# A change to a kernel

A Trainium2 kernel in raw Bass. Each change is traced through the code before it is run; then its result is given, and at the end why.

## The inputs

The reference program's inputs, by name, type and shape:

~~~text
x: float32 [8, 256, 512]
ctx_2048: float32 [8, 256, 512]
mask_1x1xSxS2_fc1: float32 [1, 1, 256, 256]
mask_Bx1xSxS2_ff1: float32 [8, 1, 256, 256]
L0_xattn_Wq: float32 [256, 256]
L0_xattn_Wk: float32 [256, 256]
L0_xattn_Wv: float32 [256, 256]
L0_xattn_Wo: float32 [256, 256]
L0_xattn_ln_q_g: float32 [256]
L0_xattn_ln_q_b: float32 [256]
L0_xattn_ln_kv_g: float32 [256]
L0_xattn_ln_kv_b: float32 [256]
L0_xattn_ffn_ln_g: float32 [256]
L0_xattn_ffn_ln_b: float32 [256]
L0_xattn_W1: float32 [256, 512]
L0_xattn_b1: float32 [512]
L0_xattn_W2: float32 [512, 256]
L0_xattn_b2: float32 [256]
L1_xattn_ln1_s: float32 [512]
L1_xattn_ln1_b: float32 [512]
L1_xattn_w_qkv: float32 [512, 1536]
L1_xattn_b_qkv: float32 [1536]
L1_xattn_w_ao: float32 [512, 512]
L1_xattn_b_ao: float32 [512]
L1_xattn_ln2_s: float32 [512]
L1_xattn_ln2_b: float32 [512]
L1_xattn_w_q: float32 [512, 512]
L1_xattn_b_q: float32 [512]
L1_xattn_w_kv: float32 [512, 1024]
L1_xattn_b_kv: float32 [1024]
L1_xattn_w_co: float32 [512, 512]
L1_xattn_b_co: float32 [512]
L1_xattn_ln3_s: float32 [512]
L1_xattn_ln3_b: float32 [512]
L1_xattn_w1: float32 [512, 2048]
L1_xattn_b1: float32 [2048]
L1_xattn_w2: float32 [2048, 512]
L1_xattn_b2: float32 [512]
~~~

## The kernel

This version passes the check below. Parts that the changes do not touch are left out, as marked.

~~~python
from contextlib import ExitStack
import concourse.bass as bass
from concourse import mybir
F32 = mybir.dt.float32
F32R = mybir.dt.float32r
BF16 = mybir.dt.bfloat16
ALU = mybir.AluOpType
ACT = mybir.ActivationFunctionType
AX_X = mybir.AxisListType.X
P = 128
BANK = 512
EPS = 1e-5
HEADS = 16
class Signal:
    def __init__(self, ctx, nc, name, per, unit=1):
        self.sem = ctx.enter_context(nc.semaphore(name))
        self.per = per
        self.unit = unit
    def at(self, b, n):
        return b * (self.per * self.unit) + n * self.unit
class Banks:
    def __init__(self, ctx, nc, name, n, read, **order):
        self.n = n
        self.tile = ctx.enter_context(nc.psum_tensor(name, [P, n, BANK], F32))
        self.read = read
        self.order = order
    def bank(self, section, use):
        return self.tile[:, self.order[section].index(use) % self.n, :]
    def claim(self, eng, section, use, b, late=False):
        at = self.order[section].index(use)
        if late and section == "steady":
            b = b + 1
        if at >= self.n:
            signal, n, is_late = self.read[self.order[section][at - self.n]]
            batch = b - 1 if is_late and section == "steady" else b
            eng.wait_ge(signal.sem, signal.at(batch, n))
        elif section != "first":
            k = at % self.n
            batch = b - 1 if section == "steady" else b
            if section == "steady":
                for i, u in list(enumerate(self.order["first"]))[::-1]:
                    if i % self.n == k:
                        signal, n, _ = self.read[u]
                        eng.wait_ge(signal.sem, signal.at(0, n))
                        break
            signal, n, is_late = [self.read[u] for i, u in enumerate(self.order["steady"]) if i % self.n == k][-1]
            eng.wait_ge(signal.sem, signal.at(batch, 0 if is_late else n))
        return self.bank(section, use)
def rowwise(v, tiles):
    return v.rearrange("(t p) -> p t", t=tiles)
def first_layer(nc, sems, x, ctx_in, pos, ident_in, W, hid, scratch_q, scratch_k, scratch_m):
    B, C, T = x.shape
    CT = C // P
    TT = T // P
    DH = C // HEADS
# ... lines 56 to 58 left out
    GROUP = P // 32
    NG = HEADS // GROUP
    RING = GROUP + 1
    Q_PARTS = (0, 0, 1, 1, 0, 2)
    K_PARTS = (0, 1, 0, 1, 2, 0)
    ROWS = len(Q_PARTS) * DH
    ROWS_M = ROWS + 3
    with ExitStack() as ctx:
        def sb(name, shape, dt=F32):
            return ctx.enter_context(nc.sbuf_tensor("a_" + name, shape, dt))
        def sig(name, per, unit=1):
            return Signal(sems, nc, "a_" + name, per, unit)
# ... lines 71 to 97 left out
        pt = sb("pt", [P, RING, TT, T])
        ctxr = sb("ctxr", [P, 2, T])
        rsum = sb("rsum", [P, NG, TT, GROUP])
# ... lines 101 to 140 left out
        pv_done = sig("pv_done", NG)
# ... lines 142 to 154 left out
        front = [("tok", s, u) for s in range(2) for u in range(2)]
# ... lines 156 to 161 left out
        late = tail1 + tail2 + tail3
        read = {("m",): (m_rest, 1)}
# ... lines 164 to 172 left out
        read = {u: (*r, u in late) for u, r in read.items()}
        banks = Banks(ctx, nc, "a_d", 3, read, first=front + front2 + attn,
                      steady=front + tail1 + front2 + tail2 + tail3 + attn, last=late)
        score = ctx.enter_context(nc.psum_tensor("a_score", [P, 2, 2, BANK], F32))
        ctxp = ctx.enter_context(nc.psum_tensor("a_ctxp", [P, BANK], F32))
# ... lines 178 to 180 left out
        def _(sp):
# ... lines 182 to 194 left out
            def steps(b, fetch):
# ... lines 196 to 204 left out
                for s, (st, scr, order) in enumerate(((qst, scratch_q, Q_PARTS), (kst, scratch_k, K_PARTS))):
                    sp.wait_ge(parts_out[s].sem, parts_out[s].at(b, 3))
                    for c, part in enumerate(order):
                        sp.dma_start(st[c * DH:(c + 1) * DH, :, :],
                                     scr[b, part].rearrange("(h d) n -> d h n", d=DH)).then_inc(stacked.sem, 16)
# ... lines 210 to 229 left out
        def _(pool):
# ... lines 231 to 247 left out
            def front(b):
# ... lines 249 to 258 left out
        def _(pe_):
# ... lines 260 to 279 left out
            def front_b(sec, b):
                turn_to_channels(sec, b, 0, tokn[0])
                turn_to_channels(sec, b, 1, tokn[1])
                for s, (name, w, src) in enumerate((("q", wq, qnT), ("k", wk, kvnT))):
                    pe_.wait_ge(chan_done[s].sem, chan_done[s].at(b, CT))
                    for m in range(CT):
                        bank = banks.claim(pe_, sec, (name, m), b)
                        for k in range(CT):
                            mm = nc.tensor.matmul(bank, w[:, k, m * P:(m + 1) * P], src[:, k, :],
                                                  start=(k == 0), stop=(k == CT - 1))
                        mm.then_inc(qk_filled.sem, 1)
                for u in range(2):
                    bank = banks.claim(pe_, sec, ("v", u), b)
                    for t in range(2):
                        at = (2 * u + t) * P
                        for k in range(CT):
                            mm = nc.tensor.matmul(bank[:, t * C:(t + 1) * C], kvnT[:, k, at:at + P], wv[:, k, :],
                                                  start=(k == 0), stop=(k == CT - 1))
                    mm.then_inc(v_filled.sem, 1)
            def row_maxima(b, h):
                if h == 0:
                    pe_.wait_ge(stacked.sem, stacked.at(b, 2 * len(Q_PARTS)))
                for p in range(2):
# ... lines 303 to 306 left out
                    for j in range(2):
                        q = (2 * p + j) * P
                        mm = nc.tensor.matmul(score[:, p, j, :], qst[0:ROWS, h, q:q + P], kst[0:ROWS, h, :],
                                              start=True, stop=True)
                    mm.then_inc(score_filled.sem, 1)
# ... lines 312 to 317 left out
            def shifted_scores(b, h):
                if h == 0:
                    pe_.wait_ge(m_in.sem, m_in.at(b, 1))
                for p in range(2):
                    if h:
                        pe_.wait_ge(exp_done.sem, exp_done.at(b, 2 * h + p - 1))
                    for j in range(2):
                        k = (2 * p + j) * P
                        mm = nc.tensor.matmul(score[:, p, j, :], kst[0:ROWS_M, h, k:k + P], qst[0:ROWS_M, h, :],
                                              start=True, stop=True)
                    mm.then_inc(score_filled.sem, 1)
            def weigh_values(b, g):
# ... lines 330 to 333 left out
                for k in range(TT):
                    for j in range(GROUP):
                        h = GROUP * g + j
                        mm = nc.tensor.matmul(ctxp[32 * j:32 * j + 32, :], vaug[:, k, h, :], pt[:, h % RING, k, :],
                                              start=(k == 0), stop=(k == TT - 1), tile_position=(0, 32 * j))
                mm.then_inc(pv_done.sem, 1)
# ... lines 340 to 354 left out
            def tail_a(sec, b):
# ... lines 356 to 363 left out
                for m in range(CT):
                    bank = banks.claim(pe_, sec, ("y", m), b, late=True)
                    for k in range(CT):
                        mm = nc.tensor.matmul(bank, wo[:, k, m * P:(m + 1) * P], ctxT[:, k, :],
                                              start=(k == 0), stop=(k == CT - 1))
                    mm.then_inc(y_filled.sem, 1)
# ... lines 370 to 373 left out
            def tail_c(sec, b, m):
                if m < FT:
# ... lines 376 to 378 left out
                    for k in range(CT):
                        mm = nc.tensor.matmul(bank, w1[:, k, m * P:(m + 1) * P], hT[:, k, :],
                                              start=(k == 0), stop=(k == CT - 1))
                    mm.then_inc(f1_filled.sem, 1)
                else:
# ... lines 384 to 387 left out
                    for k in range(FT):
                        mm = nc.tensor.matmul(bank, w2[:, k, m * P:(m + 1) * P], gT[:, k, :],
                                              start=(k == 0), stop=(k == FT - 1))
                    mm.then_inc(f2_filled.sem, 1)
# ... lines 392 to 398 left out
            with pe_.Fori(0, B - 1) as i:
# ... lines 400 to 407 left out
                attention("steady", i + 1)
# ... lines 409 to 413 left out
        def _(act):
            def to_channels(sec, b, s, dst):
                for c in range(CT):
                    act.wait_ge(chan_filled[s].sem, chan_filled[s].at(b, c + 1))
                    nc.scalar.activation(dst[:, c, :], banks.bank(sec, ("chan", s, c)), ACT.Identity,
                                         bias=shifts[:, s, c:c + 1], scale=gains[:, s, c:c + 1]).then_inc(chan_done[s].sem, 1)
            def front_b(sec, b):
# ... lines 421 to 432 left out
                act.wait_ge(pv_done.sem, pv_done.at(b, 0))
                for u in range(2):
                    act.wait_ge(v_filled.sem, v_filled.at(b, u + 1))
                    nc.scalar.activation(vaug[:, 2 * u:2 * u + 2, :, 0:DH],
                                         banks.bank(sec, ("v", u)).rearrange("p (t h d) -> p t h d", t=2, d=DH),
                                         ACT.Copy).then_inc(v_done.sem, 1)
            def attention(sec, b):
# ... lines 440 to 443 left out
                for h in range(HEADS):
                    act.wait_ge(pv_done.sem, pv_done.at(b, 0 if h < RING else (h - RING) // GROUP + 1))
                    for p in range(2):
                        act.wait_ge(score_filled.sem, score_filled.at(b, 2 * HEADS + 2 * h + p + 1))
                        nc.scalar.activation(pt[:, h % RING, 2 * p:2 * p + 2, :], score[:, p, :, :], ACT.Exp,
# ... lines 449 to 457 left out
            def tail_c(sec, b):
                act.wait_ge(f2_filled.sem, f2_filled.at(b, 0))
                for m in range(FT):
                    act.wait_ge(f1_filled.sem, f1_filled.at(b, m + 1))
                    nc.scalar.activation(gT[:, m, :], banks.bank(sec, ("f1", m)), ACT.Gelu,
                                         bias=b1[:, m:m + 1]).then_inc(g_done.sem, 1)
# ... lines 464 to 467 left out
            with act.Fori(0, B - 1) as i:
                tail_a("steady", i)
                front_b("steady", i + 1)
                tail_b("steady", i)
                tail_c("steady", i)
                attention("steady", i + 1)
# ... lines 474 to 477 left out
        def _(dve):
            def normalise(sec, b, s):
# ... lines 480 to 484 left out
                nc.vector.drain()
                for t in range(TT):
                    last = nc.vector.bn_aggr(mv[:, s, t, :], stats[:, s, t, :])
                nc.vector.drain()
# ... lines 489 to 517 left out
            def divide_context(sec, b, g):
                dve.wait_ge(ctx_filled.sem, ctx_filled.at(b, g + 1))
                bank = banks.bank(sec, ("ctx", g)).rearrange("p (t j c) -> p t j c", t=TT, c=32)
                nc.vector.reciprocal(rsum[:, g, :, :], bank[:, :, :, DH]).then_inc(ctx_sum.sem, 1)
# ... lines 522 to 524 left out
                out = ctxt[:, :, g * GROUP * DH:(g + 1) * GROUP * DH].rearrange("p t (j d) -> p t j d", d=DH)
                nc.vector.tensor_tensor(out, bank[:, :, :, 0:DH],
                                        rsum[:, g, :, :].unsqueeze(3).broadcast_to([P, TT, GROUP, DH]),
                                        ALU.mult).then_inc(ctx_tok.sem, 1)
            def attention(sec, b):
# ... lines 530 to 536 left out
                for g in range(NG):
                    dve.wait_ge(pv_done.sem, pv_done.at(b, g + 1))
                    dve.wait_ge(ctx_filled.sem, ctx_filled.at(b, max(g - 1, 0)))
                    nc.vector.tensor_copy(ctxr[:, g % 2, :], ctxp[:]).then_inc(ctx_raw.sem, 1)
# ... lines 541 to 561 left out
            nc.vector.memset(vaug[:, :, :, DH:DH + 1], 1.0).then_inc(consts.sem, 1)
# ... lines 563 to 568 left out
            with dve.Fori(0, B - 1) as i:
                front_a("steady", i + 1)
                tail_a("steady", i)
                front_b("steady", i + 1)
                tail_b("steady", i)
                for h in range(HEADS):
                    row_maximum(i + 1, h)
                    if h in (HEADS - 4, HEADS - 2):
                        tail_c("steady", i, (h - HEADS + 4) // 2)
                attention("steady", i + 1)
# ... lines 579 to 582 left out
def attention_layer(nc, sems, hid, enc_in, masks, ident_in, W, mid_out, scratch):
    B, S, D = hid.shape
    KT = D // P
    TT = S // P
    DH = D // HEADS
    SCALE = float(DH) ** -0.5
# ... lines 589 to 592 left out
    ROWS = len(Q_PARTS) * DH
    HH = HEADS // 2
    G = 4
    NU = HEADS // G * TT
    SELF, CROSS = 0, 1
    def unit(u):
        half, rest = divmod(u, NU // 2)
        tile, four = divmod(rest, HH // G)
        return half, tile, four
    with ExitStack() as ctx:
        def sb(name, shape, dt=F32):
            return ctx.enter_context(nc.sbuf_tensor("b_" + name, shape, dt))
        def sig(name, per, unit=1):
            return Signal(sems, nc, "b_" + name, per, unit)
        wqkv = sb("wqkv", [P, KT, 3 * D])
        wkv = sb("wkv", [P, KT, 2 * D])
        wq2 = sb("wq2", [P, KT, D])
        wout = [sb(f"wout{a}", [P, KT, D]) for a in range(2)]
# ... lines 611 to 616 left out
        bout = [sb(f"bout{a}", [P, D]) for a in range(2)]
        ident = sb("ident", [P, P])
        half = sb("half", [P, 1])
        mask = [sb(f"mask{a}", [P, TT, S]) for a in range(2)]
        minus = [sb(f"minus{a}", [P, TT, S]) for a in range(2)]
        xt = sb("xt", [P, TT, D])
        x1 = sb("x1", [P, TT, D])
        xn = sb("xn", [P, TT, D])
        enc = sb("enc", [P, TT, D])
        lnT = sb("lnT", [P, KT, S])
        encT = sb("encT", [P, KT, S])
        stats = sb("stats", [P, 2, TT, 6])
        mv = sb("mv", [P, 2, TT, 2])
        vare = sb("vare", [P, 2, TT])
        rstd = sb("rstd", [P, 2, TT])
        full = sb("full", [P, KT, S])
        parts = sb("parts", [P, 2, KT, S], F32R)
        qst = sb("qst", [ROWS, 2, HH, S], F32R)
        kst = sb("kst", [ROWS, 2, HH, S], F32R)
        val = [sb(f"val{a}", [P, TT, D]) for a in range(2)]
# ... lines 637 to 646 stand in the diff
        enc_load = sig("enc_load", 1, 16)
        mask_in = sig("mask_in", 1, 16)
        set_up = sig("set_up", 1)
        minus_half = sig("minus_half", 1)
        minus_done = sig("minus_done", 1)
        x_biased = [sig(f"x_biased{a}", 1) for a in range(2)]
        var_done = [sig(f"var_done{a}", 1) for a in range(2)]
        rstd_done = [sig(f"rstd_done{a}", 1) for a in range(2)]
# ... lines 655 to 666 left out
        k_parts = [sig(f"k_parts{a}", 1) for a in range(2)]
        q_out = [sig(f"q_out{a}", 2, 16) for a in range(2)]
        k_out = [sig(f"k_out{a}", 2, 16) for a in range(2)]
        stacked = [[sig(f"stacked{a}{h}", 2 * len(Q_PARTS), 16) for h in range(2)] for a in range(2)]
        score_filled = [sig(f"score_filled{a}", NU) for a in range(2)]
        masked = [sig(f"masked{a}", NU) for a in range(2)]
        max_done = [sig(f"max_done{a}", NU) for a in range(2)]
        exp_done = [sig(f"exp_done{a}", NU) for a in range(2)]
# ... lines 675 to 683 stand in the diff
        x_out = sig("x_out", 1, 16)
        front = [("turn", 0, u) for u in range(2)] + [("q", 0, u) for u in range(2)]
        front += [("k", 0, u) for u in range(2)] + [("v", 0, t_) for t_ in range(TT)]
        encode = [("enc", u) for u in range(2)]
        encode += [("k", 1, u) for u in range(2)] + [("v", 1, t_) for t_ in range(TT)]
# ... lines 689 to 695 stand in the diff
        order_last = late
        order_steady = before + front + attend_uses(1) + output_uses(1)
        read = {("enc", u): (enc_done, u + 1) for u in range(2)}
        for a in range(2):
            read |= {("turn", a, u): (ln_done[a], 2 * u + 2) for u in range(2)}
            read |= {("q", a, u): (q_full[a], 2 * u + 2) for u in range(2)}
# ... lines 702 to 713 stand in the diff
        def _(sp):
            def load(dst, src, columns=False):
                sp.dma_start(dst, src, allow_slow_non_contiguous=columns).then_inc(weights_in.sem, 16)
            def tokens(v):
                return v.rearrange("(t p) n -> p t n", p=P)
            sp.dma_start(xt[:], tokens(hid[0])).then_inc(x_in.sem, 16)
            load(ident[:], ident_in)
# ... lines 721 to 728 left out
            for a, n in enumerate(("b_ao", "b_co")):
                load(bout[a][:], W[n].rearrange("(a n) -> a n", a=1).broadcast_to([P, D]))
# ... lines 731 to 733 left out
            def put(a, b, which):
                ready, out = (q_parts, q_out) if which == 0 else (k_parts, k_out)
                sp.wait_ge(ready[a].sem, ready[a].at(b, 1))
                for part in range(2):
                    sp.dma_start(scratch[a][which][b, part].rearrange("(k p) n -> p k n", p=P),
                                 parts[:, part].bitcast(F32)).then_inc(out[a].sem, 16)
            def stack(a, b, h, kinds=(0, 1), first=False):
                if a == SELF:
                    if not first:
                        sp.wait_ge(score_filled[CROSS].sem, score_filled[CROSS].at(b - 1, (h + 1) * NU // 2))
                else:
                    sp.wait_ge(score_filled[SELF].sem, score_filled[SELF].at(b, (h + 1) * NU // 2))
                for which, (out, st, order) in enumerate(((q_out, qst, Q_PARTS), (k_out, kst, K_PARTS))):
                    if which not in kinds:
                        continue
                    sp.wait_ge(out[a].sem, out[a].at(b, 2))
                    for c, part in enumerate(order):
                        sp.dma_start(st[c * DH:(c + 1) * DH, h, :, :].bitcast(F32),
                                     scratch[a][which][b, part, h * HH * DH:(h + 1) * HH * DH, :].rearrange(
                                         "(h d) n -> d h n", d=DH)).then_inc(stacked[a][h].sem, 16)
            def front_puts(b):
                put(SELF, b, 0)
                put(SELF, b, 1)
            def late_steps(b, more):
# ... lines 758 to 760 left out
                put(CROSS, b, 1)
# ... lines 762 to 764 left out
                stack(CROSS, b, 0, (1,))
                stack(CROSS, b, 1, (1,))
                put(CROSS, b, 0)
                stack(CROSS, b, 0, (0,))
                stack(CROSS, b, 1, (0,))
                if more:
                    front_puts(b + 1)
                    stack(SELF, b + 1, 0)
                    stack(SELF, b + 1, 1)
                    sp.wait_ge(max_done[CROSS].sem, max_done[CROSS].at(b, NU))
# ... lines 775 to 778 left out
            stack(SELF, 0, 0, first=True)
            stack(SELF, 0, 1, first=True)
# ... lines 781 to 785 left out
        def _(pool):
# ... lines 787 to 789 left out
            def rsqrt(b, a):
                pool.wait_ge(var_done[a].sem, var_done[a].at(b, 1))
                nc.gpsimd.tensor_tensor(rstd[:, a, :], vare[:, a, :], half[:].broadcast_to([P, TT]),
                                        ALU.pow).then_inc(rstd_done[a].sem, 1)
            def add_bias(b, a, x):
                pool.wait_ge(xn_done[a].sem, xn_done[a].at(b, 1))
                nc.gpsimd.tensor_tensor(x[:], x[:], bout[a][:].unsqueeze(1).broadcast_to([P, TT, D]),
# ... lines 797 to 807 left out
        def _(pe):
            def turn(sec, b, use, src, filled):
                for u in range(2):
                    bank = banks.claim(pe, sec, use + (u,), b, late=use != ("turn", 0))
                    for j in range(2):
                        for t_ in range(TT):
                            k = 2 * u + j
                            last = nc.tensor.transpose(bank[:, (j * TT + t_) * P:(j * TT + t_ + 1) * P],
                                                       src[:, t_, k * P:(k + 1) * P], ident[:])
                    last.then_inc(filled.sem, 1)
            def project(sec, b, use, w, col, src, filled, is_late):
                for u in range(2):
                    bank = banks.claim(pe, sec, use + (u,), b, late=is_late)
                    for j in range(2):
                        m = col + (2 * u + j) * P
                        for k in range(KT):
                            mm = nc.tensor.matmul(bank[:, j * S:(j + 1) * S], w[:, k, m:m + P], src[:, k, :],
                                                  start=(k == 0), stop=(k == KT - 1))
                    mm.then_inc(filled.sem, 1)
            def by_token(sec, b, use, w, col, src, filled, is_late):
                for t_ in range(TT):
                    bank = banks.claim(pe, sec, use + (t_,), b, late=is_late)
                    for k in range(KT):
                        mm = nc.tensor.matmul(bank, src[:, k, t_ * P:(t_ + 1) * P], w[:, k, col:col + D],
                                              start=(k == 0), stop=(k == KT - 1))
                    mm.then_inc(filled.sem, 1)
            def front_turn(sec, b):
                pe.wait_ge(xn_done[0].sem, xn_done[0].at(b, 1))
                turn(sec, b, ("turn", 0), xn, turn_filled[0])
            def front_project(sec, b):
                pe.wait_ge(ln_done[0].sem, ln_done[0].at(b, KT))
                project(sec, b, ("q", 0), wqkv, 0, lnT, q_filled[0], False)
                project(sec, b, ("k", 0), wqkv, D, lnT, k_filled[0], False)
            def front_values(sec, b):
                by_token(sec, b, ("v", 0), wqkv, 2 * D, lnT, v_filled[0], False)
            def encode(sec, b):
                pe.wait_ge(enc_load.sem, enc_load.at(b, 1))
                turn(sec, b, ("enc",), enc, enc_filled)
                pe.wait_ge(enc_done.sem, enc_done.at(b, 2))
                project(sec, b, ("k", 1), wkv, 0, encT, k_filled[1], True)
                by_token(sec, b, ("v", 1), wkv, D, encT, v_filled[1], True)
            def scores(b, a, u, first=False):
                h, q, four = unit(u)
                if u % (NU // 2) == 0:
# ... lines 852 to 854 left out
                elif a == CROSS:
                    pe.wait_ge(masked[SELF].sem, masked[SELF].at(b, NU - 1 + u))
                elif not first:
                    pe.wait_ge(masked[CROSS].sem, masked[CROSS].at(b - 1, NU - 1 + u))
                for j in range(G):
                    hh = four * G + j
                    mm = nc.tensor.matmul(score[:, u % 2, j // 2, (j % 2) * S:(j % 2 + 1) * S],
                                          qst[:, h, hh, q * P:(q + 1) * P], kst[:, h, hh, :],
                                          start=True, stop=True)
                mm.then_inc(score_filled[a].sem, 1)
            def attend(sec, b, a):
                def turn_probs(u):
                    pe.wait_ge(exp_done[a].sem, exp_done[a].at(b, u + 1))
                    for k in range(TT):
                        bank = banks.claim(pe, sec, ("pt", a, u, k), b, late=True)
                        for j in range(G):
                            last = nc.tensor.transpose(bank[:, j * P:(j + 1) * P], pr[:, u % 2, j, k * P:(k + 1) * P], ident[:])
                        last.then_inc(pt_filled[a].sem, 1)
                def weigh(u):
                    h, q, four = unit(u)
# ... lines 875 to 893 stand in the diff
                        scores(b, a, u + 2)
                    turn_probs(u)
                    if u:
# ... lines 897 to 904 stand in the diff
                pe.wait_ge(xn_done[1].sem, xn_done[1].at(b, 1))
                turn(sec, b, ("turn", 1), xn, turn_filled[1])
                pe.wait_ge(ln_done[1].sem, ln_done[1].at(b, KT))
                project(sec, b, ("q", 1), wq2, 0, lnT, q_filled[1], True)
            pe.wait_ge(weights_in.sem, 16 * WEIGHTS)
            front_turn("first", 0)
            front_project("first", 0)
            front_values("first", 0)
            scores(0, SELF, 0, first=True)
            scores(0, SELF, 1, first=True)
            def late_steps(sec, b, more):
                attend(sec, b, SELF)
                output(sec, b, SELF)
# ... lines 918 to 922 left out
                scores(b, CROSS, 0)
                scores(b, CROSS, 1)
                if more:
                    front_values(sec, b + 1)
                attend(sec, b, CROSS)
                if more:
                    scores(b + 1, SELF, 0)
                    scores(b + 1, SELF, 1)
                output(sec, b, CROSS)
            with pe.Fori(0, B - 1) as i:
                late_steps("steady", i, True)
            late_steps("last", B - 1, False)
        @block.scalar
        def _(act):
            def turned(sec, b, a):
                for k in range(KT):
                    act.wait_ge(turn_filled[a].sem, turn_filled[a].at(b, k // 2 + 1))
                    bank = banks.bank(sec, ("turn", a, k // 2))
                    nc.scalar.activation(lnT[:, k, :], bank[:, (k % 2) * S:(k % 2 + 1) * S], ACT.Identity,
                                         bias=shifts[:, a, k:k + 1], scale=gains[:, a, k:k + 1]).then_inc(ln_done[a].sem, 1)
            def biased(sec, b, use, a, filled, done, bias, scale):
                for k in range(KT):
                    act.wait_ge(filled[a].sem, filled[a].at(b, k // 2 + 1))
                    bank = banks.bank(sec, (use, a, k // 2))
                    nc.scalar.activation(full[:, k, :], bank[:, (k % 2) * S:(k % 2 + 1) * S], ACT.Identity,
                                         bias=bias[:, k:k + 1], scale=scale).then_inc(done[a].sem, 1)
            def front(sec, b, first):
# ... lines 950 to 957 left out
            def values(sec, b, a):
                for t_ in range(TT):
                    act.wait_ge(v_filled[a].sem, v_filled[a].at(b, t_ + 1))
                    nc.scalar.activation(val[a][:, t_, :], banks.bank(sec, ("v", a, t_)), ACT.Copy).then_inc(v_done[a].sem, 1)
            def encode(sec, b):
# ... lines 963 to 967 left out
                biased(sec, b, "k", 1, k_filled, k_full, bkv[:, 0:KT], 1.0)
                values(sec, b, 1)
            def exponentials(b, a, u, first=False):
                act.wait_ge(max_done[a].sem, max_done[a].at(b, u + 1))
                if u >= 2:
                    act.wait_ge(pt_filled[a].sem, pt_filled[a].at(b, (u - 1) * TT))
                elif a == CROSS:
# ... lines 975 to 988 stand in the diff
                    for k in range(TT):
                        act.wait_ge(pt_filled[a].sem, pt_filled[a].at(b, u * TT + k + 1))
                        if k == 0:
                            if u >= 2:
                                act.wait_ge(pv_done[a].sem, pv_done[a].at(b, u - 1))
                        nc.scalar.activation(pt[:, u % 2, k, :], banks.bank(sec, ("pt", a, u, k)), ACT.Copy).then_inc(pt_done[a].sem, 1)
                exponentials(b, a, 1)
                for u in range(NU):
                    keep(u)
                    if u + 2 < NU:
                        exponentials(b, a, u + 2)
# ... lines 1000 to 1009 stand in the diff
                biased(sec, b, "q", 1, q_filled, q_full, bqs[:, 1, :], SCALE)
            act.wait_ge(weights_in.sem, 16 * WEIGHTS)
            act.wait_ge(set_up.sem, 2)
            front("first", 0, True)
            values("first", 0, 0)
            exponentials(0, SELF, 0, first=True)
            def late_steps(sec, b, more):
                attend(sec, b, SELF)
                output(sec, b, SELF)
                encode(sec, b)
                second(sec, b)
                if more:
                    front(sec, b + 1, False)
                exponentials(b, CROSS, 0)
                if more:
                    values(sec, b + 1, 0)
                attend(sec, b, CROSS)
                if more:
                    exponentials(b + 1, SELF, 0)
                output(sec, b, CROSS)
            with act.Fori(0, B - 1) as i:
                late_steps("steady", i, True)
            late_steps("last", B - 1, False)
        @block.vector
        def _(dve):
            def normalise(b, a, x):
                for t_ in range(TT):
                    nc.vector.bn_stats(stats[:, a, t_, :], x[:, t_, :])
                nc.vector.drain()
                for t_ in range(TT):
                    last = nc.vector.bn_aggr(mv[:, a, t_, :], stats[:, a, t_, :])
                nc.vector.drain()
                nc.vector.tensor_scalar(vare[:, a, :], mv[:, a, :, 1], EPS, None, ALU.add).then_inc(var_done[a].sem, 1)
            def apply(b, a, x):
                dve.wait_ge(rstd_done[a].sem, rstd_done[a].at(b, 1))
                for t_ in range(TT):
                    last = nc.vector.tensor_scalar(xn[:, t_, :], x[:, t_, :], mv[:, a, t_, 0:1], rstd[:, a, t_:t_ + 1],
                                                   ALU.subtract, ALU.mult)
                last.then_inc(xn_done[a].sem, 1)
            def split(b, full_done, ready, out, out_count):
# ... lines 1050 to 1053 left out
                nc.vector.drain()
# ... lines 1055 to 1070 left out
            def soften(b, a, u, first=False):
                h, q, four = unit(u)
# ... lines 1073 to 1075 left out
                elif a == CROSS:
                    dve.wait_ge(exp_done[SELF].sem, exp_done[SELF].at(b, NU - 1 + u))
                elif not first:
                    dve.wait_ge(exp_done[CROSS].sem, exp_done[CROSS].at(b - 1, NU - 1 + u))
                nc.vector.tensor_tensor(t[:, u % 2], score[:, u % 2].rearrange("p x (y n) -> p (x y) n", y=2),
                                        mask[a][:, q, :].unsqueeze(1).broadcast_to([P, G, S]), ALU.mult).then_inc(masked[a].sem, 1)
                nc.vector.drain()
                for j in range(G):
                    last = nc.vector.tensor_tensor_reduce(t[:, u % 2, j, :], t[:, u % 2, j, :], minus[a][:, q, :], -1.0, HUGE,
# ... lines 1085 to 1107 stand in the diff
                    dve.wait_ge(x_out.sem, x_out.at(b, 0))
                x = xt if a == SELF else x1
                for t_ in range(TT):
                    dve.wait_ge(o_filled[a].sem, o_filled[a].at(b, t_ + 1))
                    nc.vector.tensor_tensor(x1[:, t_, :], banks.bank(sec, ("o", a, t_)), x[:, t_, :], ALU.add).then_inc(x_done[a].sem, 1)
            def second_norm(b):
                dve.wait_ge(x_done[0].sem, x_done[0].at(b, TT))
                normalise(b, 1, x1)
# ... lines 1116 to 1121 stand in the diff
            front_norm(0)
            front_apply(0, True)
            front_split(0, True)
            soften(0, SELF, 0, first=True)
            soften(0, SELF, 1, first=True)
            def late_steps(sec, b, more):
                attend(b, SELF)
                output(sec, b, SELF)
                second_norm(b)
                split(b, k_full[1], k_parts[1], k_out[0], k_out[0].at(b, 2))
                dve.wait_ge(mask_in.sem, mask_in.at(b, 1))
                negative(b)
                if more:
                    front_norm(b + 1)
                split(b, q_full[1], q_parts[1], k_out[1], k_out[1].at(b, 2))
                if more:
                    front_apply(b + 1, False)
                    front_split(b + 1, False)
                dve.wait_ge(minus_done.sem, minus_done.at(b, 1))
                soften(b, CROSS, 0)
                soften(b, CROSS, 1)
                attend(b, CROSS)
                if more:
                    soften(b + 1, SELF, 0)
                    soften(b + 1, SELF, 1)
                output(sec, b, CROSS)
            with dve.Fori(0, B - 1) as i:
                late_steps("steady", i, True)
            late_steps("last", B - 1, False)
def network_layer(nc, sems, mid_in, ident_in, W, out):
    B, S, D = mid_in.shape
    KT = D // P
    TT = S // P
    F = W["w1"].shape[1]
    FT = F // P
    with ExitStack() as ctx:
        def sb(name, shape, dt=F32):
            return ctx.enter_context(nc.sbuf_tensor("c_" + name, shape, dt))
        def sig(name, per, unit=1):
            return Signal(sems, nc, "c_" + name, per, unit)
        w1 = sb("w1", [P, KT, F])
        w2 = sb("w2", [P, FT, D])
# ... lines 1164 to 1166 left out
        b2 = sb("b2", [P, D])
        ident = sb("ident", [P, P])
        half = sb("half", [P, 1])
        xt = sb("xt", [P, TT, D])
        xn = sb("xn", [P, TT, D])
        xb = sb("xb", [P, TT, D])
# ... lines 1173 to 1176 left out
        lnT = sb("lnT", [P, KT, S])
        gT = sb("gT", [P, FT, S])
        res = sb("res", [P, TT, D])
# ... lines 1180 to 1194 left out
        turns = [("turn", u) for u in range(2)]
        ups = [("f1", u) for u in range(FT // 2)]
        downs = [("f2", t_) for t_ in range(TT)]
        read = {("turn", u): (ln_done, 2 * u + 2, False) for u in range(2)}
        read |= {("f1", u): (g_done, 2 * u + 2, True) for u in range(FT // 2)}
        read |= {("f2", t_): (res_done, t_ + 1, True) for t_ in range(TT)}
        banks = Banks(ctx, nc, "c_d", 6, read, first=turns, steady=ups + turns + downs, last=ups + downs)
        block = ctx.enter_context(nc.Block())
# ... lines 1203 to 1205 left out
        def _(sp):
# ... lines 1207 to 1213 left out
            load(b2[:], W["b2"].rearrange("(a n) -> a n", a=1).broadcast_to([P, D]))
# ... lines 1215 to 1226 left out
        def _(pool):
# ... lines 1228 to 1230 left out
            with pool.Fori(0, B) as b:
                pool.wait_ge(var_done.sem, var_done.at(b, 1))
                nc.gpsimd.tensor_tensor(rstd[:], vare[:], half[:].broadcast_to([P, TT]), ALU.pow).then_inc(rstd_done.sem, 1)
                pool.wait_ge(xn_done.sem, xn_done.at(b, 1))
                pool.wait_ge(res_done.sem, res_done.at(b, 0))
                nc.gpsimd.tensor_tensor(xb[:], xt[:], b2[:].unsqueeze(1).broadcast_to([P, TT, D]), ALU.add).then_inc(xb_done.sem, 1)
        @block.tensor
        def _(pe):
            def turn(sec, b):
                pe.wait_ge(xn_done.sem, xn_done.at(b, 1))
                for u in range(2):
                    bank = banks.claim(pe, sec, ("turn", u), b)
                    for j in range(2):
                        for t_ in range(TT):
                            k = 2 * u + j
                            last = nc.tensor.transpose(bank[:, (j * TT + t_) * P:(j * TT + t_ + 1) * P],
                                                       xn[:, t_, k * P:(k + 1) * P], ident[:])
                    last.then_inc(turn_filled.sem, 1)
            def up(sec, b):
                pe.wait_ge(ln_done.sem, ln_done.at(b, KT))
                for u in range(FT // 2):
                    bank = banks.claim(pe, sec, ("f1", u), b, late=True)
                    for j in range(2):
                        m = (2 * u + j) * P
                        for k in range(KT):
                            mm = nc.tensor.matmul(bank[:, j * S:(j + 1) * S], w1[:, k, m:m + P], lnT[:, k, :],
                                                  start=(k == 0), stop=(k == KT - 1))
                    mm.then_inc(f1_filled.sem, 1)
            def down(sec, b):
                pe.wait_ge(g_done.sem, g_done.at(b, FT))
                for t_ in range(TT):
                    bank = banks.claim(pe, sec, ("f2", t_), b, late=True)
                    for k in range(FT):
                        mm = nc.tensor.matmul(bank, gT[:, k, t_ * P:(t_ + 1) * P], w2[:, k, :],
                                              start=(k == 0), stop=(k == FT - 1))
                    mm.then_inc(f2_filled.sem, 1)
            pe.wait_ge(weights_in.sem, 16 * 6)
            turn("first", 0)
            pe.wait_ge(w2_in.sem, 16)
            with pe.Fori(0, B - 1) as i:
                up("steady", i)
                turn("steady", i + 1)
                down("steady", i)
# ... lines 1274 to 1276 left out
        def _(act):
            def turned(sec, b):
                act.wait_ge(f1_filled.sem, f1_filled.at(b, 0))
                for k in range(KT):
                    act.wait_ge(turn_filled.sem, turn_filled.at(b, k // 2 + 1))
                    nc.scalar.activation(lnT[:, k, :], banks.bank(sec, ("turn", k // 2))[:, (k % 2) * S:(k % 2 + 1) * S],
                                         ACT.Identity, bias=shift[:, k:k + 1], scale=gain[:, k:k + 1]).then_inc(ln_done.sem, 1)
            def gelu(sec, b):
                act.wait_ge(f2_filled.sem, f2_filled.at(b, 0))
                for m in range(FT):
                    act.wait_ge(f1_filled.sem, f1_filled.at(b, m // 2 + 1))
                    nc.scalar.activation(gT[:, m, :], banks.bank(sec, ("f1", m // 2))[:, (m % 2) * S:(m % 2 + 1) * S],
                                         ACT.Gelu_apprx_tanh, bias=b1[:, m:m + 1]).then_inc(g_done.sem, 1)
            act.wait_ge(weights_in.sem, 16 * 6)
            turned("first", 0)
            with act.Fori(0, B - 1) as i:
                gelu("steady", i)
                turned("steady", i + 1)
            gelu("last", B - 1)
        @block.vector
        def _(dve):
            def normalise(b):
                dve.wait_ge(x_in.sem, x_in.at(b, 1))
                for t_ in range(TT):
                    nc.vector.bn_stats(stats[:, t_, :], xt[:, t_, :])
                nc.vector.drain()
                for t_ in range(TT):
                    last = nc.vector.bn_aggr(mv[:, t_, :], stats[:, t_, :])
                nc.vector.drain()
# ... lines 1306 to 1308 left out
                for t_ in range(TT):
                    last = nc.vector.tensor_scalar(xn[:, t_, :], xt[:, t_, :], mv[:, t_, 0:1], rstd[:, t_:t_ + 1],
                                                   ALU.subtract, ALU.mult)
                last.then_inc(xn_done.sem, 1)
            def add(sec, b):
                dve.wait_ge(xb_done.sem, xb_done.at(b, 1))
                dve.wait_ge(x_out.sem, x_out.at(b, 0))
                for t_ in range(TT):
                    dve.wait_ge(f2_filled.sem, f2_filled.at(b, t_ + 1))
                    nc.vector.tensor_tensor(res[:, t_, :], banks.bank(sec, ("f2", t_)), xb[:, t_, :], ALU.add).then_inc(res_done.sem, 1)
            dve.wait_ge(weights_in.sem, 16 * 6)
            normalise(0)
            with dve.Fori(0, B - 1) as i:
                normalise(i + 1)
                add("steady", i)
# ... lines 1324 to 1328 left out
def build(nc, a, out):
    x = a["x"]
    B, C, T = x.shape
# ... lines 1332 to 1372 left out
~~~

## The check

Each version is built for the chip and then run in the instruction-level simulator with its race detector on. The run must end, and the outputs must be finite and agree with the reference within bounds. A version can fail by a data race, a semaphore race, a deadlock, NaN or inf, wrong values, a read of memory that it has not written, or a refusal by the build. The simulator fills memory that was never written with NaN and refuses most reads of bytes that still belong to an earlier tile.

## Change 1, to the kernel above

~~~diff
--- before.py
+++ after.py
@@ -637,10 +637,9 @@
         t = sb("t", [P, 2, G, S])
         nmax = sb("nmax", [P, NU, G])
         pr = sb("pr", [P, 2, G, S])
-        esum = sb("esum", [P, NU, G])
-        rsum = sb("rsum", [P, NU, G])
+        ones = sb("ones", [P, DH])
+        inverse = sb("inverse", [P, 2, P])
         pt = sb("pt", [P, 2, TT, G * P])
-        cx = sb("cx", [P, TT, D])
         cxT = sb("cxT", [P, KT, S])
         weights_in = sig("weights_in", 1, 16)
         x_in = sig("x_in", 1, 16)
@@ -675,9 +674,7 @@
         pt_filled = [sig(f"pt_filled{a}", NU * TT) for a in range(2)]
         pt_done = [sig(f"pt_done{a}", NU * TT) for a in range(2)]
         pv_done = [sig(f"pv_done{a}", NU) for a in range(2)]
-        recip_done = [sig(f"recip_done{a}", NU // 2) for a in range(2)]
-        cx_done = [sig(f"cx_done{a}", NU // 2) for a in range(2)]
-        cxT_filled = [sig(f"cxT_filled{a}", 2) for a in range(2)]
+        cx_done = [sig(f"cx_done{a}", NU) for a in range(2)]
         cxT_done = [sig(f"cxT_done{a}", KT) for a in range(2)]
         o_filled = [sig(f"o_filled{a}", TT) for a in range(2)]
         x_done = [sig(f"x_done{a}", TT) for a in range(2)]
@@ -689,7 +686,7 @@
         def attend_uses(a):
             return [("pt", a, u, k) for u in range(NU) for k in range(TT)]
         def output_uses(a):
-            return [("cxT", a, u) for u in range(2)] + [("o", a, t_) for t_ in range(TT)]
+            return [("o", a, t_) for t_ in range(TT)]
         second = [("turn", 1, u) for u in range(2)] + [("q", 1, u) for u in range(2)]
         before = attend_uses(0) + output_uses(0) + encode + second
         late = before + attend_uses(1) + output_uses(1)
@@ -702,12 +699,11 @@
             read |= {("k", a, u): (k_full[a], 2 * u + 2) for u in range(2)}
             read |= {("v", a, t_): (v_done[a], t_ + 1) for t_ in range(TT)}
             read |= {("pt", a, u, k): (pt_done[a], u * TT + k + 1) for u in range(NU) for k in range(TT)}
-            read |= {("cxT", a, u): (cxT_done[a], 2 * u + 2) for u in range(2)}
             read |= {("o", a, t_): (x_done[a], t_ + 1) for t_ in range(TT)}
         read = {u: (*r, u in late) for u, r in read.items()}
         banks = Banks(ctx, nc, "b_d", 3, read, first=front, steady=order_steady, last=order_last)
         score = ctx.enter_context(nc.psum_tensor("b_score", [P, 2, 2, BANK], F32))
-        ctxp = ctx.enter_context(nc.psum_tensor("b_ctxp", [P, BANK], F32))
+        ctxp = ctx.enter_context(nc.psum_tensor("b_ctxp", [P, 2, 2, P], F32))
         WEIGHTS = 16
         block = ctx.enter_context(nc.Block())
         @block.sync
@@ -875,19 +871,18 @@
                     pe.wait_ge(pt_done[a].sem, pt_done[a].at(b, (u + 1) * TT))
                     if u == 0:
                         pe.wait_ge(v_done[a].sem, v_done[a].at(b, TT))
-                    if four == 0:
-                        if u:
-                            pe.wait_ge(cx_done[a].sem, cx_done[a].at(b, u // 2))
-                        elif a == CROSS:
-                            pe.wait_ge(cx_done[SELF].sem, cx_done[SELF].at(b, NU // 2))
-                        else:
-                            pe.wait_ge(cx_done[CROSS].sem, cx_done[CROSS].at(b, 0))
-                    for j in range(G):
-                        head = (h * HH + four * G + j) * DH
+                    if u >= 2:
+                        pe.wait_ge(cx_done[a].sem, cx_done[a].at(b, u - 1))
+                    elif a == CROSS:
+                        pe.wait_ge(cx_done[SELF].sem, cx_done[SELF].at(b, NU - 1 + u))
+                    for which in range(2):
                         for k in range(TT):
-                            mm = nc.tensor.matmul(ctxp[:, (four * G + j) * DH:(four * G + j + 1) * DH],
-                                                  pt[:, u % 2, k, j * P:(j + 1) * P], val[a][:, k, head:head + DH],
-                                                  start=(k == 0), stop=(k == TT - 1))
+                            for j in range(G):
+                                head = (h * HH + four * G + j) * DH
+                                values = val[a][:, k, head:head + DH] if which == 0 else ones[:]
+                                mm = nc.tensor.matmul(ctxp[j * DH:(j + 1) * DH, u % 2, which, :], values,
+                                                      pt[:, u % 2, k, j * P:(j + 1) * P],
+                                                      start=(k == 0), stop=(k == TT - 1), tile_position=(0, j * DH))
                     mm.then_inc(pv_done[a].sem, 1)
                 for u in range(NU):
                     if u + 2 < NU:
@@ -897,8 +892,6 @@
                         weigh(u - 1)
                 weigh(NU - 1)
             def output(sec, b, a):
-                pe.wait_ge(cx_done[a].sem, cx_done[a].at(b, NU // 2))
-                turn(sec, b, ("cxT", a), cx, cxT_filled[a])
                 pe.wait_ge(cxT_done[a].sem, cxT_done[a].at(b, KT))
                 by_token(sec, b, ("o", a), wout[a], 0, cxT, o_filled[a], True)
             def second(sec, b):
@@ -975,14 +968,9 @@
                     act.wait_ge(pt_filled[SELF].sem, pt_filled[SELF].at(b, (NU - 1 + u) * TT))
                 elif not first:
                     act.wait_ge(pt_filled[CROSS].sem, pt_filled[CROSS].at(b - 1, (NU - 1 + u) * TT))
-                if u == 0:
-                    if a == CROSS:
-                        act.wait_ge(recip_done[SELF].sem, recip_done[SELF].at(b, NU // 2))
-                    elif not first:
-                        act.wait_ge(recip_done[CROSS].sem, recip_done[CROSS].at(b - 1, NU // 2))
                 for j in range(G):
                     last = nc.scalar.activation(pr[:, u % 2, j, :], t[:, u % 2, j, :], ACT.Exp, scale=-1.0,
-                                                bias=nmax[:, u, j:j + 1], accum_out=esum[:, u, j:j + 1])
+                                                bias=nmax[:, u, j:j + 1])
                 last.then_inc(exp_done[a].sem, 1)
             def attend(sec, b, a):
                 def keep(u):
@@ -1000,10 +988,8 @@
             def output(sec, b, a):
                 bias = bqkv[:, 2 * KT:3 * KT] if a == SELF else bkv[:, KT:2 * KT]
                 for k in range(KT):
-                    act.wait_ge(cxT_filled[a].sem, cxT_filled[a].at(b, k // 2 + 1))
-                    bank = banks.bank(sec, ("cxT", a, k // 2))
-                    nc.scalar.activation(cxT[:, k, :], bank[:, (k % 2) * S:(k % 2 + 1) * S], ACT.Identity,
-                                         bias=bias[:, k:k + 1]).then_inc(cxT_done[a].sem, 1)
+                    act.wait_ge(cx_done[a].sem, cx_done[a].at(b, k // 2 * (NU // 2) + NU // 2 - 1 + k % 2))
+                    nc.scalar.activation(cxT[:, k, :], cxT[:, k, :], ACT.Identity, bias=bias[:, k:k + 1]).then_inc(cxT_done[a].sem, 1)
             def second(sec, b):
                 turned(sec, b, 1)
                 act.wait_ge(k_parts[1].sem, k_parts[1].at(b, 1))
@@ -1085,23 +1071,20 @@
                                                           ALU.add, ALU.min, accum_out=nmax[:, u, j:j + 1])
                 last.then_inc(max_done[a].sem, 1)
             def attend(b, a):
-                def divide(n):
-                    h, q, _ = unit(2 * n)
-                    dve.wait_ge(pv_done[a].sem, pv_done[a].at(b, 2 * n + 2))
-                    nc.vector.reciprocal(rsum[:, 2 * n:2 * n + 2, :], esum[:, 2 * n:2 * n + 2, :]).then_inc(recip_done[a].sem, 1)
-                    dve.wait_ge(recip_done[a].sem, recip_done[a].at(b, n + 1))
-                    if n == 0:
-                        if a == CROSS:
-                            dve.wait_ge(cxT_filled[SELF].sem, cxT_filled[SELF].at(b, 2))
-                    nc.vector.tensor_tensor(cx[:, q, h * HH * DH:(h + 1) * HH * DH].rearrange("p (h d) -> p h d", d=DH),
-                                            ctxp[:, 0:HH * DH].rearrange("p (h d) -> p h d", d=DH),
-                                            rsum[:, 2 * n:2 * n + 2, :].rearrange("p a b -> p (a b)").unsqueeze(2).broadcast_to([P, HH, DH]),
+                def divide(u):
+                    h, q, four = unit(u)
+                    dve.wait_ge(pv_done[a].sem, pv_done[a].at(b, u + 1))
+                    nc.vector.reciprocal(inverse[:, u % 2, :], ctxp[:, u % 2, 1, :])
+                    if u == 0 and a == CROSS:
+                        dve.wait_ge(o_filled[SELF].sem, o_filled[SELF].at(b, TT))
+                    nc.vector.drain()
+                    nc.vector.tensor_tensor(cxT[:, 2 * h + four, q * P:(q + 1) * P], ctxp[:, u % 2, 0, :], inverse[:, u % 2, :],
                                             ALU.mult).then_inc(cx_done[a].sem, 1)
                 for u in range(2, NU):
                     soften(b, a, u)
-                    if u % 2 == 1:
-                        divide(u // 2 - 1)
-                divide(NU // 2 - 1)
+                    divide(u - 2)
+                divide(NU - 2)
+                divide(NU - 1)
             def output(sec, b, a):
                 dve.wait_ge(x_biased[a].sem, x_biased[a].at(b, 1))
                 if a == SELF:
@@ -1116,6 +1099,7 @@
                 apply(b, 1, x1)
             dve.wait_ge(weights_in.sem, 16 * WEIGHTS)
             nc.vector.tensor_scalar(minus[0][:], mask[0][:], 1.0, MASKED, ALU.subtract, ALU.mult)
+            nc.vector.memset(ones[:], 1.0)
             nc.vector.tensor_scalar(bqs[:, 0, :], bqkv[:, 0:KT], SCALE, None, ALU.mult).then_inc(set_up.sem, 1)
             nc.vector.tensor_scalar(bqs[:, 1, :], bq2[:], SCALE, None, ALU.mult).then_inc(set_up.sem, 1)
             dve.wait_ge(set_up.sem, 2)
~~~

### Trace

**Step 1. The hunks.**
- H1: SBUF `esum`, `rsum`, `cx` go; `ones` [P, DH] and `inverse` [P, 2, P] come.
- H2: `recip_done`, `cxT_filled` go; `cx_done` counts NU per batch.
- H3, H4: the ("cxT", a, u) uses leave the rotation of `b_d`; `ctxp` becomes PSUM [P, 2, 2, P].
- H5: PE `weigh` gets new `cx_done` waits, loses the SELF wait on `cx_done[CROSS]`, and swaps operands into column tiles.
- H6: PE `output` loses a `cx_done` wait and `turn`.
- H7: ACT `exponentials` loses the `recip_done` waits and `accum_out`.
- H8: ACT `output` adds bias to `cxT` in place, waiting on `cx_done`.
- H9: DVE `divide(u)` runs per unit, reads `ctxp`, writes `inverse` and `cxT`.
- H10: DVE memset of `ones`.

**Step 2. Sizes.** `by_token` writes D columns into a whole bank, so D = 512, KT = 4, DH = 32. `project` puts two S-wide blocks in a bank, so S = 256, TT = 2. HH = 8, NU = 16 // 4 · 2 = 8. `unit(u)` gives h = u // 4, q = (u % 4) // 2, four = u % 2.

**Step 3. PSUM space and layout.** `ctxp` holds 2·2·128·4 = 2048 bytes per partition, one bank as before; 3 + 4 + 1 = 8 banks. Slot 0 is bytes 0 to 1023, slot 1 bytes 1024 to 2047. Both slots lie in the same bank, on all four quadrants.

**Step 4. Operands and flags of `weigh`.** The stationary operand is `val[a][:, k, head:head+32]` or `ones[:]`, [128, 32]; the moving one is `pt[...]` [128, 128]; the output is 32 partitions from 32j with `tile_position=(0, j * DH)`, so column tile and start partition agree. Each j owns one quadrant. Per quadrant the order is: which 0 with k = 0 (start), k = 1; then which 1 with k = 0 (start), k = 1. Does the second start spoil the first group? The Trainium skill, "PSUM — Partial Sum Buffer", says a first matmul clears written-bits over bank × quadrant and leaves data alone. The which-0 group is finished by then, and the other slot's groups too, so all sums survive.

**Step 5. PE against DVE on `ctxp`, batch 0, SELF.**
- `weigh(0)`: waits `pt_done` ≥ 2 and `v_done` ≥ 2, writes slot 0, raises `pv_done[0]` to 1.
- `divide(0)`: `dve.wait_ge(pv_done[a].sem, pv_done[a].at(b, u + 1))` = 1, then `reciprocal` reads `ctxp[:, 0, 1, :]` and the multiply reads `ctxp[:, 0, 0, :]`, raising `cx_done[0]` to 1.
- `weigh(1)`: waits `pt_done` ≥ 4. `u >= 2` is false and `a == CROSS` is false, so no `cx_done` wait. It writes slot 1.

Is `weigh(1)` ordered against `divide(0)` by some other chain? `pt_done` ≥ 4 comes from `keep(1)`, after `turn_probs(1)`, after `exp_done` 2, after `soften(0, SELF, 1)`. DVE issues `divide(0)` after `soften(2)`, later than that. Before `weigh(1)` PE also issues `scores(4)` and `turn_probs(2)`; the latter needs `exp_done` 3, hence `soften(2)` complete, which still precedes `divide(0)`. The first-branch waits of `scores` (lines 852 to 854) are left out; `scores(4)` reuses score slot 0, whose last reader is `soften(2)`, and the printed branches wait only on `masked`. In the other direction `divide(0)` waits for `pv_done` 1 only. Nothing printed orders the PE write of slot 1 against the DVE reads of slot 0.

The bytes are disjoint, but the same skill page states that a TensorE write and a VectorE read on one bank × quadrant collide even at disjoint columns, and that guarding must be by bank, not address. The old code held this: `weigh` with `four == 0` waited for the division of all earlier units, and `divide(n)` waited for both units in the bank, so PE and DVE never shared it.

**Step 6. Middle and last trips.** `weigh(5)` waits `cx_done` ≥ 4, the end of `divide(3)`, last reader of slot 1. `divide(4)` reads slot 0 after `pv_done` 5, exactly when PE is free to go on. `weigh(5)` follows `turn_probs(6)`, which needs `soften(6)`; `divide(4)` is issued right behind `soften(6)`, so the two run in the same window. `weigh(7)` waits `cx_done` ≥ 6 and follows `weigh(6)` directly, while `divide(6)` starts on `pv_done` 7: the plainest overlap. The pair recurs for every u from 1 to 7, in both attentions.

**Step 7. Boundaries.** `weigh(CROSS, 0)` waits `cx_done[SELF]` ≥ 8b + 7. PE's `output(SELF)` has already waited `cxT_done` at KT, whose k = 3 step needed `cx_done` at 8, so the bank is free. For SELF of batch b + 1 the removed wait is covered likewise by `output(b, CROSS)` on PE.

**Step 8. `cxT` indices and waits.** `divide(u)` writes chunk 2h + four, columns q·128. Partitions 32j + d are channel (8h + 4·four + j)·32 + d, which is chunk 2h + four. Chunk 0 comes from u = 0, 2; chunk 1 from 1, 3; chunk 2 from 4, 6; chunk 3 from 5, 7. ACT waits 3, 4, 7, 8 for k = 0 to 3, meaning `divide(2)`, `(3)`, `(6)`, `(7)` are done: exact. Every column is written before the in-place read.

Overwriting `cxT`: CROSS `divide(0)` waits `o_filled[SELF]` at TT before its multiply. SELF `divide(0)` of the next batch follows DVE's `output(CROSS)`, which waited `o_filled[CROSS]` up to TT.

**Step 9. DVE neighbours and `ones`.** `nc.vector.drain()` separates `reciprocal` from the multiply reading `inverse`. The multiply has one PSUM input. `inverse[:, u % 2]` is rewritten by `divide(u + 2)`, with the drain of `divide(u + 1)` between. The memset of `ones` precedes the `set_up` increments on the in-order DVE queue; DVE waits `set_up` ≥ 2 before the `soften` chain that leads to `weigh(0)`. The sums are at least one exp(0) term, so the reciprocal is finite.

**Step 10. Deadlock and rotation.** `weigh(u)` needs `divide(u − 2)`, which needs `soften(u)` and `weigh(u − 2)`; `scores(u)` is issued earlier on PE. No cycle. Two uses fewer per attention shift bank numbers, but `claim` and `bank` both derive from the same `order` lists, and `read` lost exactly the removed keys. ACT's removed `recip_done` waits guarded only `esum`, which is gone.

**Step 11. Weighing.** Indices, counts, accumulation flags and liveness close. The one open fault is steps 5 and 6: PE writes one half of the single `ctxp` bank while DVE reads the other half with no semaphore between, first at `weigh(1)` against `divide(0)` in batch 0, and on every schedule the pair is unordered. A pass would need detection by byte only. The forecast is a PSUM bank conflict reported as a data race.

Verdict before the run: it fails with a data race (chance of passing: 12 in 100).

### Result

The version failed with a data race.

~~~text
PsumBankConflict: PSUM bank conflict (core 0): PE WRITE(b_ctxp) and the earlier DVE READ(b_ctxp) both use PSUM bank 7, partitions 0-31, and nothing orders them: the earlier instruction is DVE instruction #799 and engine PE is only synchronized with DVE instructions through #797.
Prior Instruction I-4537 : DVE TensorTensor out=[dt.float32@b_cxT_set:[[1024, 128], [1, 128]]] in=[dt.float32@b_ctxp_set:[[512, 128], [1, 128]], dt.float32@b_inverse_set:[[256, 128], [1, 128]]] op=AluOpType.mult  update:S[b_cx_done0]++1
Current Instruction I-2558 :  PE Matmult wait:S[b_pt_done0]>=R[PE_tmp_2555] out=[dt.float32@b_ctxp_set+256:[[512, 32], [1, 128]]] in=[dt.float32@b_pt_set+1024:[[2048, 128], [1, 128]], dt.float32@b_val0_set+128:[[1024, 128], [1, 32]]] start_tensor_calc=True stop_tensor_calc=False tile_size=(128, 32) tile_position=(0, 0) 
~~~

## Trying a fix

Steps 5 and 6 found it: the message's PE write at `b_ctxp_set+256` is `weigh(1)`, and DVE #799 is `divide(0)`'s multiply, sharing bank 7. `weigh(u)` must await every earlier division; with PSUM full at eight banks, tightening `cx_done` is the repair.

~~~diff
--- before.py
+++ after.py
@@ -872,8 +872,8 @@
                     if u == 0:
                         pe.wait_ge(v_done[a].sem, v_done[a].at(b, TT))
-                    if u >= 2:
-                        pe.wait_ge(cx_done[a].sem, cx_done[a].at(b, u - 1))
+                    if u:
+                        pe.wait_ge(cx_done[a].sem, cx_done[a].at(b, u))
                     elif a == CROSS:
-                        pe.wait_ge(cx_done[SELF].sem, cx_done[SELF].at(b, NU - 1 + u))
+                        pe.wait_ge(cx_done[SELF].sem, cx_done[SELF].at(b, NU))
                     for which in range(2):
                         for k in range(TT):
~~~

`weigh(u)` now starts after `divide(u - 1)`, and `divide(u)` still awaits `weigh(u)`, so PE and DVE alternate on the bank. The new risk is a deadlock: `divide(u - 1)` follows `soften(u + 1)`, whose scores PE issues before `weigh(u)`, and needs `weigh(u - 1)`, so no cycle appears. SELF at u = 0 stays covered through `cxT_done`. A second fault hidden by this one is the remaining doubt. Chance of passing: 86 in 100.

The patched version passed the check.

The run confirms that the two waits on `cx_done` together pass; the CROSS wait at `NU` was not tested alone, and step 7 already found that bank free. The patched version was not run on a chip. The fault is cured. The patch gives up overlap between PE's writes and DVE's reads of `ctxp`, so its second slot no longer serves that. The forecast's "`divide(u - 1)` follows `soften(u + 1)`" fails at u = 7: `divide(6)` follows `divide(5)`. Its deadlock argument also rests on waits of `scores` and `soften` that are left out (lines 852 to 854 and 1073 to 1075); the run ended, so they close no cycle in it.

## Why change 1 failed

The rule is in the Trainium skill, "PSUM — Partial Sum Buffer": two engines may not use one bank × quadrant unordered, even at disjoint columns. On a chip an overlap raises a collision error and the reads can return wrong data.

Before the change, `four == 0` waited `cx_done` at `u // 2`, and `divide(n)` waited for both units in the bank, so PE's next writes followed DVE's reads.

The trace in hindsight. Step 5 decided it, on the layout of step 3. It leaned on the left-out waits of `scores(4)`; the message settles that they do not order this pair. It also settles step 11's doubt: detection is by bank, not byte.

The later pairs of step 6 are the same fault, and the run stopped before reporting them; the patched version orders them too. It keeps the `cxT` waits, the drain and the memset of steps 8 and 9, which pass in the simulator.

To carry over. When a change double-buffers a PSUM tensor that one engine writes and another reads, add up the bytes per partition. If both slots share a 2 KiB bank on any quadrant, a wait on the reader two steps back alone leaves the write unordered against the read of the other slot.
